# A change to a kernel

A Trainium2 kernel in Tile for eight cores. Each change is traced through the code before it is run; then its result is given, and at the end why.

## The inputs

From the reference program:

~~~python
kernel_name = 'mk_prb_d1_jaxref_r8_0222c1'
~~~

The reference program's inputs, by name, type and shape, before any split over the cores:

~~~text
L0_attn_q_input: bfloat16 [4, 512, 256]
L0_attn_Wq: bfloat16 [256, 256]
L0_attn_bq: bfloat16 [256]
L0_attn_Wk: bfloat16 [16, 256]
L0_attn_bk: bfloat16 [16]
L0_attn_Wv: bfloat16 [16, 256]
L0_attn_bv: bfloat16 [16]
L0_attn_Wo: bfloat16 [256, 256]
L0_attn_bo: bfloat16 [256]
L0_ffn_w_router: bfloat16 [256, 32]
L0_ffn_corr_bias: bfloat16 [32]
L0_ffn_gate_w: bfloat16 [32, 256, 176]
L0_ffn_up_w: bfloat16 [32, 256, 176]
L0_ffn_down_w: bfloat16 [32, 176, 256]
L0_ffn_sh_gate_w: bfloat16 [256, 352]
L0_ffn_sh_up_w: bfloat16 [256, 352]
L0_ffn_sh_down_w: bfloat16 [352, 256]
~~~

## The kernel

This version passes the check below.

~~~python
import concourse.bass as bass
import concourse.tile as tile
from concourse import mybir
from concourse.masks import make_identity
BF = mybir.dt.bfloat16
F32 = mybir.dt.float32
ALU = mybir.AluOpType
ACT = mybir.ActivationFunctionType
AX = mybir.AxisListType
T = 512
NT = 4
D = 256
E = 32
EL = 16
M = 176
NH = 8
JG = 11
JR = 2 * JG
JT = JR + 2
SPEC = 2
SAFE2 = 4900.0
ALL8 = [list(range(8))]
PE, DVE, ACTE, POOL = (mybir.EngineType.PE, mybir.EngineType.DVE, mybir.EngineType.Activation, mybir.EngineType.Pool)
def input_shard_spec():
    b = ("core_a", "core_b")
    return {
        "L0_attn_q_input": (b, None, None),
        "L0_attn_Wq": ("hbm", None),
        "L0_attn_bq": ("hbm",),
        "L0_attn_Wo": (None, "hbm"),
        "L0_ffn_gate_w": ("hbm", None, None),
        "L0_ffn_up_w": ("hbm", None, None),
        "L0_ffn_down_w": ("hbm", None, None),
        "L0_ffn_sh_gate_w": (None, "hbm"),
        "L0_ffn_sh_up_w": (None, "hbm"),
        "L0_ffn_sh_down_w": ("hbm", None),
    }
def kernel(tc, ins, outs):
    nc = tc.nc
    out = outs[0]
    x_d = ins["L0_attn_q_input"]
    with (
        tc.sbuf_pool(name="const", bufs=1) as cp,
        tc.sbuf_pool(name="wts", bufs=1) as wp,
        tc.sbuf_pool(name="act", bufs=1) as ap,
        tc.sbuf_pool(name="small", bufs=1) as sp,
        tc.sbuf_pool(name="work", bufs=4) as kp,
        tc.manual_schedule(),
    ):
        x_sb = ap.tile([128, NT, D], BF, name="x_sb")
        xr = x_d[0, :, :].rearrange("(n p) d -> p n d", p=128)
        nc.sync.dma_start(out=x_sb[:, 0:2, :], in_=xr[:, 0:2, :])
        nc.scalar.dma_start(out=x_sb[:, 2:4, :], in_=xr[:, 2:4, :])
        wq_sb = wp.tile([128, D], BF, name="wq_sb")
        nc.scalar.dma_start(out=wq_sb[:], in_=ins["L0_attn_Wq"][:, :])
        wr = wp.tile([128, 2, E], BF, name="wr")
        nc.sync.dma_start(out=wr[:], in_=ins["L0_ffn_w_router"][:, :].rearrange("(p k) e -> p k e", k=2))
        wkv_sb = wp.tile([32, D], BF, name="wkv_sb")
        nc.sync.dma_start(out=wkv_sb[0:16, :], in_=ins["L0_attn_Wk"][:, :])
        nc.sync.dma_start(out=wkv_sb[16:32, :], in_=ins["L0_attn_Wv"][:, :])
        wqT = wp.tile([128, 2, 2, 4, 32], BF, name="wqT")
        wkT = wp.tile([128, 2, 4, 32], BF, name="wkT")
        wvT = wp.tile([128, 2, 17], BF, name="wvT")
        bq_r = wp.tile([1, 2, 4, 32], BF, name="bq_r")
        bk_r = wp.tile([1, 4, 32], BF, name="bk_r")
        bv_r = wp.tile([1, 17], BF, name="bv_r")
        ones = cp.tile([128, 128], BF, name="ones")
        eps = sp.tile([128, 1], F32, name="eps")
        nc.vector.memset(ones[:], 1.0)
        nc.vector.memset(wqT[:], 0.0)
        nc.vector.memset(bq_r[:], 0.0)
        nc.vector.memset(bk_r[:], 0.0)
        nc.vector.memset(bv_r[:], 1.0)
        nc.vector.memset(bk_r[:, :, 16:17], 1.0)
        nc.vector.memset(eps[:], 1e-5)
        nc.vector.memset(wkT[:], 0.0)
        nc.vector.memset(wvT[:], 0.0)
        nc.scalar.preload_act_table_set("natural_log_exp_and_others")
        nc.sync.dma_start(out=bq_r[:, :, :, 0:16], in_=ins["L0_attn_bq"][:].rearrange("(o s j d) -> o (s j) d", o=1, s=2, j=4))
        nc.sync.dma_start(out=bk_r[:, :, 0:16], in_=ins["L0_attn_bk"][:].unsqueeze(0).unsqueeze(0).broadcast_to([1, 4, 16]))
        nc.sync.dma_start(out=bv_r[:, 0:16], in_=ins["L0_attn_bv"][:].unsqueeze(0))
        ident = cp.tile([128, 128], BF, name="ident")
        make_identity(nc, ident[:])
        mneg = cp.tile([128, 128], BF, name="mneg")
        nc.gpsimd.memset(mneg[:], 0.0)
        nc.gpsimd.affine_select(out=mneg[:], in_=mneg[:], pattern=[[1, 128]], base=0, channel_multiplier=-1,
                                compare_op=ALU.is_gt, fill=-1e30)
        kz = ap.tile([128, 4, T], BF, name="kz")
        nc.gpsimd.memset(kz[:], 0.0)
        nmask = cp.tile([128, 128], F32, name="nmask")
        nc.gpsimd.memset(nmask[:], 0.0)
        nc.gpsimd.affine_select(out=nmask[:], in_=nmask[:], pattern=[[-1, 128]], base=0, channel_multiplier=1,
                                compare_op=ALU.is_gt, fill=-1e30)
        mpad = ap.tile([128, NT, 2, 4, 32], BF, name="mpad")
        nc.gpsimd.memset(mpad[:], 0.0)
        gw = wp.tile([128, 2, EL + 1, M], BF, name="gw")
        uw = wp.tile([128, 2, EL + 1, M], BF, name="uw")
        dw = wp.tile([128, JT, D], BF, name="dw")
        cbias = wp.tile([128, E], BF, name="cbias")
        nc.sync.dma_start(out=cbias[:], in_=ins["L0_ffn_corr_bias"][:].partition_broadcast(128))
        nc.sync.dma_start(out=gw[:, :, EL, :], in_=ins["L0_ffn_sh_gate_w"][:, :].rearrange("(p k) m -> p k m", k=2))
        nc.sync.dma_start(out=uw[:, :, EL, :], in_=ins["L0_ffn_sh_up_w"][:, :].rearrange("(p k) m -> p k m", k=2))
        wo_sb = wp.tile([128, 2, 128], BF, name="wo_sb")
        bo_b = wp.tile([128, D], BF, name="bo_b")
        for g in range(2):
            for w, nm in ((gw, "L0_ffn_gate_w"), (uw, "L0_ffn_up_w")):
                for k in range(2):
                    nc.sync.dma_start(out=w[:, k, g * 8 : (g + 1) * 8, :],
                                      in_=ins[nm][g * 8 : (g + 1) * 8, :, :].rearrange("e (p k) m -> k p e m", k=2)[k])
            if g == 0:
                nc.sync.dma_start(out=wo_sb[:], in_=ins["L0_attn_Wo"][:, :].rearrange("(n p) h -> p n h", p=128))
                nc.sync.dma_start(out=bo_b[:], in_=ins["L0_attn_bo"][:].partition_broadcast(128))
        for g in range(2):
            nc.sync.dma_start(out=dw[:, g * JG : (g + 1) * JG, :],
                              in_=ins["L0_ffn_down_w"][g * 8 : (g + 1) * 8, :, :].rearrange("e m h -> (e m) h").rearrange("(p j) h -> p j h", j=JG))
        nc.sync.dma_start(out=dw[:, JR, :], in_=ins["L0_ffn_sh_down_w"][0:128, :])
        nc.sync.dma_start(out=dw[0:48, JR + 1, :], in_=ins["L0_ffn_sh_down_w"][128:176, :])
        pid = nc.gpsimd.partition_id()
        e_lo = (pid % 2) * EL
        stats = sp.tile([128, NT, 6], F32, name="stats")
        mv = sp.tile([128, NT, 2], F32, name="mv")
        rstd = sp.tile([128, NT], F32, name="rstd")
        xn = ap.tile([128, NT, D], BF, name="xn")
        xnT = ap.tile([128, 2, T], BF, name="xnT")
        xT = ap.tile([128, 2, T], BF, name="xT")
        qT = ap.tile([128, 2, T], BF, name="qT")
        sq = ap.tile([128, 3, T], BF, name="sq")
        v1 = ap.tile([128, NT, 17], BF, name="v1")
        woT = wp.tile([128, D], BF, name="woT")
        bcol = sp.tile([128, 3], F32, name="bcol")
        hsel = sp.tile([128, 4], BF, name="hsel")
        bcol4 = sp.tile([128, 2], F32, name="bcol4")
        lgs = sp.tile([128, NT + 1, E], F32, name="lgs")
        flag = sp.tile([128, 1], mybir.dt.int32, name="flag")
        at = ap.tile([128, NT, 128], BF, name="at")
        hT = ap.tile([128, JT, T], BF, name="hT")
        cB = ap.tile([128, 2, T], BF, name="cB")
        mrow = sp.tile([128, NT, NH], F32, name="mrow")
        with tc.psum_pool(name="ps_tr", bufs=2) as pt, tc.psum_pool(name="ps_pj", bufs=1) as pj:
            warm = pt.tile([128, T], F32, name="warm", tag="tr")
            wz = wqT[:, 0:2].rearrange("p k s j d -> p (k s j d)")
            def warmup(n):
                for i in range(n):
                    nc.tensor.matmul(warm[:], lhsT=ones[:], rhs=wz, start=True, stop=True)
            for m in range(2):
                for n in (2 * m, 2 * m + 1):
                    nc.vector.bn_stats(out=stats[:, n, :], in_=x_sb[:, n, :])
                for n in (2 * m, 2 * m + 1):
                    nc.vector.bn_aggr(out=mv[:, n, :], in_=stats[:, n, :])
            for m in range(2):
                r2 = rstd[:, 2 * m : 2 * m + 2]
                nc.scalar.activation(out=r2, in_=mv[:, 2 * m : 2 * m + 2, 1], func=ACT.Ln, bias=eps[:])
                nc.scalar.activation(out=r2, in_=r2, func=ACT.Exp, scale=-0.5)
            warmup(5)
            def xt(n):
                t = pt.tile([128, 2, 128], BF, name="xtp", tag="xt")
                for k in range(2):
                    nc.tensor.transpose(t[:, k, :], x_sb[:, n, k::2], ident[:])
                nc.scalar.copy(out=xT[:, :, n * 128 : (n + 1) * 128], in_=t[:])
            for n in range(4):
                xt(n)
            for k in range(2):
                t = pt.tile([128, 160], BF, name="tp", tag="tr")
                nc.tensor.transpose(t[:, 0:128], wq_sb[:, k::2], ident[:])
                nc.tensor.transpose(t[:, 128:160], wkv_sb[:, k::2], ident[0:32, 0:32])
                nc.vector.tensor_copy(out=wqT[:, k, :, :, 0:16], in_=t[:, 0:128].rearrange("p (s j d) -> p s j d", s=2, j=4))
                nc.vector.tensor_copy(out=wkT[:, k, :, 0:16], in_=t[:, 128:144].unsqueeze(1).broadcast_to([128, 4, 16]))
                nc.vector.tensor_copy(out=wvT[:, k, 0:16], in_=t[:, 144:160])
            for n in range(NT):
                nc.vector.tensor_scalar(out=xn[:, n, :], in0=x_sb[:, n, :], scalar1=mv[:, n, 0:1], scalar2=rstd[:, n : n + 1],
                                        op0=ALU.subtract, op1=ALU.mult)
            lg = pj.tile([128, NT + 1, E], F32, name="lg", tag="lg")
            b_ps = pj.tile([128, 3], F32, name="b_ps", tag="k")
            for s in range(2):
                nc.tensor.matmul(b_ps[:, s : s + 1], lhsT=bq_r[:, s, :, :].rearrange("o j d -> o (j d)"), rhs=ones[0:1, 0:1], start=True, stop=True)
            nc.tensor.matmul(b_ps[:, 2:3], lhsT=bk_r[:].rearrange("o j d -> o (j d)"), rhs=ones[0:1, 0:1], start=True, stop=True)
            nc.vector.tensor_copy(out=bcol[:], in_=b_ps[:])
            nc.vector.tensor_scalar(out=bcol4[:], in0=bcol[:, 0:2], scalar1=0.25, scalar2=None, op0=ALU.mult)
            for k in range(2):
                nc.tensor.matmul(lg[:, NT, :], lhsT=ones[:], rhs=wr[:, k, :], start=(k == 0), stop=(k == 1))
            for n in range(NT):
                for k in range(2):
                    nc.tensor.matmul(lg[:, n, :], lhsT=xT[:, k, n * 128 : (n + 1) * 128], rhs=wr[:, k, :], start=(k == 0), stop=(k == 1))
            for n in range(NT):
                t = pt.tile([128, 2, 128], BF, name="xntp", tag="tr")
                for k in range(2):
                    nc.tensor.transpose(t[:, k, :], xn[:, n, k::2], ident[:])
                (nc.scalar.copy if n % 2 else nc.vector.tensor_copy)(out=xnT[:, :, n * 128 : (n + 1) * 128], in_=t[:])
            k_ps = pj.tile([128, T], F32, name="k_ps", tag="k")
            for k in range(2):
                nc.tensor.matmul(k_ps[:], lhsT=wkT[:, k, :, :].rearrange("p j d -> p (j d)"), rhs=xnT[:, k, :], start=(k == 0), stop=(k == 1))
            q_ps = []
            for s in range(2):
                t = pt.tile([128, T], F32, name="q_ps", tag="xt")
                q_ps.append(t)
                for k in range(2):
                    nc.tensor.matmul(t[:], lhsT=wqT[:, k, s, :, :].rearrange("p j d -> p (j d)"), rhs=xnT[:, k, :], start=(k == 0), stop=(k == 1))
            def kcopy(j):
                p = slice(32 * j, 32 * j + 32)
                nc.vector.tensor_scalar(out=kz[p, j, :], in0=k_ps[p, :], scalar1=bcol[p, 2:3], scalar2=None, op0=ALU.add)
            def qcopy(s):
                nc.vector.tensor_scalar(out=qT[:, s, :], in0=q_ps[s][:], scalar1=bcol[:, s : s + 1], scalar2=0.25, op0=ALU.add, op1=ALU.mult)
            kcopy(0)
            nc.scalar.activation(out=sq[:, 2, :], in_=k_ps[:], func=ACT.Square, bias=bcol[:, 2:3])
            qcopy(0)
            for s in range(2):
                nc.scalar.activation(out=sq[:, s, :], in_=q_ps[s][:], func=ACT.Square, scale=0.25, bias=bcol4[:, s : s + 1])
            kcopy(1)
            v_ps = pt.tile([128, NT, 17], F32, name="v_ps", tag="tr")
            for n in range(NT):
                for k in range(2):
                    nc.tensor.matmul(v_ps[:, n, :], lhsT=xnT[:, k, n * 128 : (n + 1) * 128], rhs=wvT[:, k, :], start=(k == 0), stop=False)
                nc.tensor.matmul(v_ps[:, n, :], lhsT=ones[0:1, :], rhs=bv_r[:], start=False, stop=True)
            with nc.allow_low_precision("0 / 1 sums"):
                nc.vector.tensor_reduce(out=hsel[:], in_=ident[:].rearrange("p (j d) -> p j d", d=32), axis=AX.X, op=ALU.add)
            kcopy(2)
            qcopy(1)
            kcopy(3)
            nc.vector.tensor_copy(out=v1[:], in_=v_ps[:])
            nc.vector.tensor_copy(out=lgs[:], in_=lg[:])
        with tc.psum_pool(name="ps_st", bufs=2) as pst, tc.psum_pool(name="ps_o", bufs=2) as po:
            LOC = (0, 512, 1024, 896)
            def scores(h):
                s, j = h // 4, h % 4
                st = pst.tile([128, 1536], F32, name="st", tag="st")
                for sb in (0, 1, 3, 2):
                    c, w = LOC[sb], T - 128 * sb
                    nc.tensor.matmul(st[:, c : c + w], lhsT=kz[:, j, sb * 128 : (sb + 1) * 128], rhs=qT[:, s, sb * 128 : T],
                                     start=True, stop=False, skip_group_check=True)
                    nc.tensor.matmul(st[:, c : c + 128], lhsT=ident[:], rhs=mneg[:], start=False, stop=True, skip_group_check=True)
                return st
            def expo(st, p):
                nc.scalar.activation(out=p[:], in_=st[:, 0:1280], func=ACT.Exp)
            def pv(h, p, o):
                for n in range(NT):
                    for sb in range(n + 1):
                        c = LOC[sb] + (n - sb) * 128
                        nc.tensor.matmul(o[:, h % 4, n, :], lhsT=p[:, c : c + 128], rhs=v1[:, sb, :], start=(sb == 0), stop=(sb == n))
            def norm(hg, o):
                den = kp.tile([128, 4, NT, 1], F32, name="den")
                nc.vector.tensor_scalar(out=den[:], in0=o[:, :, :, 16:17], scalar1=1e-37, scalar2=None, op0=ALU.max)
                nc.vector.reciprocal(out=den[:], in_=den[:])
                nc.vector.tensor_tensor(out=at[:, :, hg * 64 : (hg + 1) * 64].rearrange("p n (h d) -> p h n d", d=16), in0=o[:, :, :, 0:16],
                                        in1=den[:].broadcast_to([128, 4, NT, 16]), op=ALU.mult)
            def row_max():
                for n in range(NT):
                    w = (n + 1) * 128
                    for h in range(NH):
                        s, j = h // 4, h % 4
                        t = po.tile([128, T], F32, name="s_ps", tag="o")
                        nc.tensor.matmul(t[:, 0:w], lhsT=qT[:, s, n * 128 : (n + 1) * 128], rhs=kz[:, j, 0:w], start=True, stop=True)
                        nc.vector.tensor_tensor(out=t[:, w - 128 : w], in0=t[:, w - 128 : w], in1=nmask[:], op=ALU.add)
                        nc.vector.tensor_reduce(out=mrow[:, n, h : h + 1], in_=t[:, 0:w], axis=AX.X, op=ALU.max, negate=True)
                    if n == 0:
                        nc.vector.memset(mrow[0:1, 0, :], 0.0)
                    nc.vector.tensor_copy(out=mpad[:, n, :, :, 16:17], in_=mrow[:, n, :].rearrange("p (s j) -> p s j", s=2).unsqueeze(3))
                for s in range(2):
                    t = po.tile([128, T], BF, name="m_ps", tag="o")
                    for n in range(NT):
                        nc.tensor.transpose(t[:, n * 128 : (n + 1) * 128], mpad[:, n, s, :, :].rearrange("p j d -> p (j d)"), ident[:])
                    nc.vector.tensor_tensor(out=qT[:, s, :], in0=qT[:, s, :], in1=t[:], op=ALU.add)
            def bound():
                qn = po.tile([128, NT, 3, 4], F32, name="qn_ps", tag="o")
                for n in range(NT):
                    for s in (2, 0, 1):
                        nc.tensor.matmul(qn[:, n, s, :], lhsT=sq[:, s, n * 128 : (n + 1) * 128], rhs=hsel[:], start=True, stop=True)
                b2 = sp.tile([128, 2], BF, name="b2")
                nc.vector.tensor_reduce(out=b2[:, 0:1], in_=qn[:, :, 0:2, :], axis=AX.XYZ, op=ALU.max)
                nc.vector.tensor_reduce(out=b2[:, 1:2], in_=qn[:, :, 2, :], axis=AX.XY, op=ALU.max)
                br = po.tile([128, 2, 128], F32, name="br_ps", tag="o")
                for a in range(2):
                    nc.tensor.matmul(br[0:1, a, :], lhsT=b2[:, a : a + 1], rhs=ident[:], start=True, stop=True)
                b1 = sp.tile([128, 3], F32, name="b1")
                nc.vector.tensor_reduce(out=b1[0:1, 0:2], in_=br[0:1, :, :], axis=AX.X, op=ALU.max)
                nc.vector.tensor_tensor(out=b1[0:1, 2:3], in0=b1[0:1, 0:1], in1=b1[0:1, 1:2], op=ALU.mult)
                nc.vector.tensor_scalar(out=flag[0:1, :], in0=b1[0:1, 2:3], scalar1=SAFE2, scalar2=None, op0=ALU.is_le)
            p = {}
            def newp(h):
                p[h] = kp.tile([128, 1280], BF, name="pT", tag="p", bufs=5)
            r1 = sp.tile([128, NT, E], F32, name="r1")
            sc = sp.tile([128, NT, E], F32, name="sc")
            sfc = sp.tile([128, NT, E], F32, name="sfc")
            cmb = sp.tile([128, NT, EL], BF, name="cmb")
            def router_logits():
                nc.vector.tensor_tensor(out=r1[:], in0=lgs[:, NT, :].unsqueeze(1).broadcast_to([128, NT, E]),
                                        in1=mv[:, :, 0:1].broadcast_to([128, NT, E]), op=ALU.mult)
                nc.vector.tensor_tensor(out=r1[:], in0=lgs[:, 0:NT, :], in1=r1[:], op=ALU.subtract)
                nc.vector.tensor_tensor(out=r1[:], in0=r1[:], in1=rstd[:].unsqueeze(2).broadcast_to([128, NT, E]), op=ALU.mult)
            def router_select():
                nc.vector.tensor_scalar(out=sc[:], in0=sc[:], scalar1=1.0, scalar2=None, op0=ALU.add)
                nc.vector.reciprocal(out=sc[:], in_=sc[:])
                nc.vector.tensor_tensor(out=sfc[:], in0=sc[:], in1=cbias[:].unsqueeze(1).broadcast_to([128, NT, E]), op=ALU.add)
                v4 = sfc[:].rearrange("p n (g a b) -> p (n g) a b", a=2, b=2)
                mx = sp.tile([128, NT * 8, 2], F32, name="mx")
                mn = sp.tile([128, NT * 8, 2], F32, name="mn")
                gs = sp.tile([128, NT * 8], F32, name="gs")
                nc.vector.tensor_tensor(out=mx[:], in0=v4[:, :, :, 0], in1=v4[:, :, :, 1], op=ALU.max)
                nc.vector.tensor_tensor(out=mn[:], in0=v4[:, :, :, 0], in1=v4[:, :, :, 1], op=ALU.min)
                nc.vector.tensor_tensor(out=mn[:], in0=mx[:], in1=mn[:], op=ALU.add)
                nc.vector.tensor_tensor(out=gs[:], in0=mx[:, :, 0], in1=mx[:, :, 1], op=ALU.add)
                nc.vector.tensor_tensor(out=mn[:, :, 0], in0=mn[:, :, 0], in1=mn[:, :, 1], op=ALU.max)
                nc.vector.tensor_tensor(out=gs[:], in0=gs[:], in1=mn[:, :, 0], op=ALU.max)
                t8 = sp.tile([128, NT, 8], F32, name="t8")
                for n in range(NT):
                    nc.vector.max(out=t8[:, n, :], in_=gs[:, n * 8 : (n + 1) * 8])
                pen = sp.tile([128, NT, 8], F32, name="pen")
                gs3 = gs[:].rearrange("p (n g) -> p n g", g=8)
                nc.vector.tensor_tensor(out=pen[:], in0=gs3, in1=t8[:, :, 3:4].broadcast_to([128, NT, 8]), op=ALU.is_lt)
                msk = sp.tile([128, NT, E], F32, name="msk")
                nc.vector.scalar_tensor_tensor(
                    out=msk[:].rearrange("p n (g a) -> p (n g) a", a=4),
                    in0=pen[:].rearrange("p n g -> p (n g)").unsqueeze(2).broadcast_to([128, NT * 8, 4]), scalar=-1e30,
                    in1=sfc[:].rearrange("p n (g a) -> p (n g) a", a=4), op0=ALU.mult, op1=ALU.add)
                t8b = sp.tile([128, NT, 8], F32, name="t8b")
                for n in range(NT):
                    nc.vector.max(out=t8b[:, n, :], in_=msk[:, n, :])
                nc.vector.tensor_tensor(out=msk[:], in0=msk[:], in1=t8b[:, :, 5:6].broadcast_to([128, NT, E]), op=ALU.is_ge)
                nc.gpsimd.tensor_tensor(out=cmb[:], in0=msk[:, :, bass.ds(e_lo, EL)], in1=sc[:, :, bass.ds(e_lo, EL)], op=ALU.mult)
            st = {}
            for h in range(SPEC):
                newp(h)
                st[h] = scores(h)
                if h == 0:
                    bound()
                expo(st[h], p[h])
            router_logits()
            safe = nc.values_load(flag[0:1, 0:1], engines=(PE, DVE, ACTE), min_val=0, max_val=1)
            with tc.If(safe < 1):
                row_max()
                for h in range(SPEC):
                    expo(scores(h), p[h])
            o = None
            for h in range(SPEC, NH + SPEC):
                if h < NH:
                    newp(h)
                    st[h] = scores(h)
                    expo(st[h], p[h])
                if h == SPEC:
                    nc.scalar.activation(out=sc[:], in_=r1[:], func=ACT.Exp, scale=-1.0)
                    router_select()
                g = h - SPEC
                if g % 4 == 0:
                    o = po.tile([128, 4, NT, 17], F32, name="o_ps", tag="o")
                pv(g, p[g], o)
                if g % 4 == 3:
                    norm(g // 4, o)
        xb = ap.tile([128, NT, D], F32, name="xb")
        cx = sp.tile([128, NT, EL, 16], BF, name="cx")
        nc.gpsimd.tensor_copy(out=cx[:], in_=cmb[:].unsqueeze(3).broadcast_to([128, NT, EL, 16]))
        for n in range(NT):
            nc.gpsimd.tensor_tensor(out=xb[:, n, :], in0=x_sb[:, n, :], in1=bo_b[:], op=ALU.add)
        atT = ap.tile([128, NT, 128], BF, name="atT")
        po_sb = ap.tile([128, NT, D], BF, name="po_sb")
        every = ap.tile([128, NT, 8, D], BF, name="every")
        fin = ap.tile([128, NT, 4, D], BF, name="fin")
        out_r = out[:, :, :].rearrange("b (n p) d -> n p b d", p=128)
        def cols(w, jt, k):
            if jt < JR:
                g, j = divmod(jt, JG)
                return w[:, k, g * 8 : (g + 1) * 8, :].rearrange("p e m -> p (e m)")[:, j::JG]
            return w[:, k, EL, 0:128] if jt == JR else w[:, k, EL, 128:176]
        with tc.psum_pool(name="ps_gu", bufs=7) as pg, tc.psum_pool(name="ps_x", bufs=1) as px:
            def rows(jt):
                r = 128 if jt < JT - 1 else 48
                g = pg.tile([128, T], F32, name="g_ps", tag="gu")
                for k in range(2):
                    nc.tensor.matmul(g[0:r, :], lhsT=cols(gw, jt, k), rhs=xnT[:, k, :], start=(k == 0), stop=(k == 1))
                u = pg.tile([128, T], F32, name="u_ps", tag="gu")
                for k in range(2):
                    nc.tensor.matmul(u[0:r, :], lhsT=cols(uw, jt, k), rhs=xnT[:, k, :], start=(k == 0), stop=(k == 1))
                sg = kp.tile([128, T], BF, name="sg")
                nc.scalar.activation(out=sg[0:r, :], in_=g[0:r, :], func=ACT.Silu)
                nc.vector.tensor_tensor(out=hT[0:r, jt, :], in0=u[0:r, :], in1=sg[0:r, :], op=ALU.mult)
            def weigh(j0, j1):
                n = j1 - j0
                nc.vector.tensor_tensor(out=hT[:, j0:j1, :], in0=hT[:, j0:j1, :],
                                        in1=cB[:, j0 // JG, :].unsqueeze(1).broadcast_to([128, n, T]), op=ALU.mult)
            rows(JR)
            rows(JR + 1)
            for jt in range(JR):
                rows(jt)
                if jt == 0:
                    t = px.tile([128, D], BF, name="tpo", tag="x")
                    for k in range(2):
                        nc.tensor.transpose(t[:, k * 128 : (k + 1) * 128], wo_sb[:, k, :], ident[:])
                    nc.scalar.copy(out=woT[:], in_=t[:])
                if jt in (1, 2):
                    t = px.tile([128, T], BF, name="cb_ps", tag="x")
                    for n in range(NT):
                        nc.tensor.transpose(t[:, n * 128 : (n + 1) * 128],
                                            cx[:, n, (jt - 1) * 8 : jt * 8, :].rearrange("p e r -> p (e r)"), ident[:])
                    nc.scalar.copy(out=cB[:, jt - 1, :], in_=t[:])
                if jt == 3:
                    t = px.tile([128, T], BF, name="at_ps", tag="x")
                    for n in range(NT):
                        nc.tensor.transpose(t[:, n * 128 : (n + 1) * 128], at[:, n, :], ident[:])
                    nc.scalar.copy(out=atT[:].rearrange("p n t -> p (n t)"), in_=t[:])
                j = jt % JG
                if j in (3, 5, 7, 9):
                    weigh(jt - 3, jt - 1)
                if j == 10:
                    weigh(jt - 2, jt)
                    weigh(jt, jt + 1)
            with tc.collective(replica_groups=ALL8, shared_outs=[every[:]], sems=4) as cc:
                def finish(n):
                    cc.wait_inc(cc.sems[n], 16, acquire=[every[:, n, :, :]])
                    ev = every[:, n, :, :].rearrange("p (b two) d -> p b two d", two=2)
                    nc.vector.tensor_tensor(out=fin[:, n, :, :], in0=ev[:, :, 0, :], in1=ev[:, :, 1, :], op=ALU.add)
                    nc.sync.dma_start(out=out_r[n], in_=fin[:, n, :, :])
                for n in range(NT):
                    ts = slice(n * 128, (n + 1) * 128)
                    y = pg.tile([128, D], F32, name="y_ps", tag="gu")
                    nc.tensor.matmul(y[:], lhsT=atT[:, n, :], rhs=woT[:], start=True, stop=False)
                    for i, jt in enumerate((JR, JR + 1, *range(JR))):
                        r = 128 if jt < JT - 1 else 48
                        nc.tensor.matmul(y[:], lhsT=hT[0:r, jt, ts], rhs=dw[0:r, jt, :], start=False, stop=(i == JT - 1))
                    nc.vector.scalar_tensor_tensor(out=po_sb[:, n, :], in0=xb[:, n, :], scalar=0.5, in1=y[:], op0=ALU.mult, op1=ALU.add)
                    cc.remote_dma_broadcast_einops(every[:, n, :, :], po_sb[:, n, :], remote_sem=cc.sems[n], repeat="R p f -> S p R f")
                    if n:
                        finish(n - 1)
                finish(NT - 1)
~~~

## The check

Each version is built for the chip and then run in the instruction-level simulator with its race detector on. The run must end, and the outputs must be finite and agree with the reference within bounds. A version can fail by a data race, a semaphore race, a deadlock, NaN or inf, wrong values, a read of memory that it has not written, or a refusal by the build. The simulator fills memory that was never written with NaN and refuses most reads of bytes that still belong to an earlier tile. Tile gives a tile its slot at its first write; tiles of one tag take their slots in the order in which the code first writes them, while other ready work may be reordered; a deadlock over slots is found when the kernel is built. The race detector takes semaphore waits and drains, with what follows from them, as order. Queue order serves between TensorE's matmuls and transposes, except in the row-tile case below; on another engine it does not order a compute instruction's write after an earlier compute instruction's read, whatever the distance. It also counts as data races, when nothing orders them, two engines on one PSUM bank and 32-partition quadrant, reads included; two matmuls from different row tiles of one tiling mode into one bank and quadrant; and two Pool instructions in which different Q7 cores both read or both write the same 16 partitions, the cores being counted from each operand's start partition. A wait on an engine's compute instruction covers its earlier compute instructions. Most reads of SBUF or PSUM bytes last written under another tensor's name are refused, padding included.

## Change 1, to the kernel above

~~~diff
--- before.py
+++ after.py
@@ -49,15 +49,15 @@
     ):
         x_sb = ap.tile([128, NT, D], BF, name="x_sb")
         xr = x_d[0, :, :].rearrange("(n p) d -> p n d", p=128)
+        nc.scalar.preload_act_table_set("natural_log_exp_and_others")
         nc.sync.dma_start(out=x_sb[:, 0:2, :], in_=xr[:, 0:2, :])
-        nc.scalar.dma_start(out=x_sb[:, 2:4, :], in_=xr[:, 2:4, :])
+        nc.gpsimd.dma_start(out=x_sb[:, 2:4, :], in_=xr[:, 2:4, :])
         wq_sb = wp.tile([128, D], BF, name="wq_sb")
-        nc.scalar.dma_start(out=wq_sb[:], in_=ins["L0_attn_Wq"][:, :])
-        wr = wp.tile([128, 2, E], BF, name="wr")
-        nc.sync.dma_start(out=wr[:], in_=ins["L0_ffn_w_router"][:, :].rearrange("(p k) e -> p k e", k=2))
+        nc.sync.dma_start(out=wq_sb[:], in_=ins["L0_attn_Wq"][:, :])
         wkv_sb = wp.tile([32, D], BF, name="wkv_sb")
         nc.sync.dma_start(out=wkv_sb[0:16, :], in_=ins["L0_attn_Wk"][:, :])
         nc.sync.dma_start(out=wkv_sb[16:32, :], in_=ins["L0_attn_Wv"][:, :])
+        wr = wp.tile([128, 2, E], BF, name="wr")
         wqT = wp.tile([128, 2, 2, 4, 32], BF, name="wqT")
         wkT = wp.tile([128, 2, 4, 32], BF, name="wkT")
         wvT = wp.tile([128, 2, 17], BF, name="wvT")
@@ -75,16 +75,19 @@
         nc.vector.memset(eps[:], 1e-5)
         nc.vector.memset(wkT[:], 0.0)
         nc.vector.memset(wvT[:], 0.0)
-        nc.scalar.preload_act_table_set("natural_log_exp_and_others")
         nc.sync.dma_start(out=bq_r[:, :, :, 0:16], in_=ins["L0_attn_bq"][:].rearrange("(o s j d) -> o (s j) d", o=1, s=2, j=4))
         nc.sync.dma_start(out=bk_r[:, :, 0:16], in_=ins["L0_attn_bk"][:].unsqueeze(0).unsqueeze(0).broadcast_to([1, 4, 16]))
         nc.sync.dma_start(out=bv_r[:, 0:16], in_=ins["L0_attn_bv"][:].unsqueeze(0))
+        nc.sync.dma_start(out=wr[:], in_=ins["L0_ffn_w_router"][:, :].rearrange("(p k) e -> p k e", k=2))
         ident = cp.tile([128, 128], BF, name="ident")
         make_identity(nc, ident[:])
         mneg = cp.tile([128, 128], BF, name="mneg")
         nc.gpsimd.memset(mneg[:], 0.0)
         nc.gpsimd.affine_select(out=mneg[:], in_=mneg[:], pattern=[[1, 128]], base=0, channel_multiplier=-1,
                                 compare_op=ALU.is_gt, fill=-1e30)
+        hsel = sp.tile([128, 4], BF, name="hsel")
+        with nc.allow_low_precision("0 / 1 sums"):
+            nc.vector.tensor_reduce(out=hsel[:], in_=ident[:].rearrange("p (j d) -> p j d", d=32), axis=AX.X, op=ALU.add)
         kz = ap.tile([128, 4, T], BF, name="kz")
         nc.gpsimd.memset(kz[:], 0.0)
         nmask = cp.tile([128, 128], F32, name="nmask")
@@ -128,7 +131,6 @@
         v1 = ap.tile([128, NT, 17], BF, name="v1")
         woT = wp.tile([128, D], BF, name="woT")
         bcol = sp.tile([128, 3], F32, name="bcol")
-        hsel = sp.tile([128, 4], BF, name="hsel")
         bcol4 = sp.tile([128, 2], F32, name="bcol4")
         lgs = sp.tile([128, NT + 1, E], F32, name="lgs")
         flag = sp.tile([128, 1], mybir.dt.int32, name="flag")
@@ -136,89 +138,103 @@
         hT = ap.tile([128, JT, T], BF, name="hT")
         cB = ap.tile([128, 2, T], BF, name="cB")
         mrow = sp.tile([128, NT, NH], F32, name="mrow")
-        with tc.psum_pool(name="ps_tr", bufs=2) as pt, tc.psum_pool(name="ps_pj", bufs=1) as pj:
-            warm = pt.tile([128, T], F32, name="warm", tag="tr")
+        with tc.psum_pool(name="ps_p", bufs=1) as pp:
+            xt_ps = pp.tile([128, NT, 2, 128], BF, name="xt_ps")
+            w_ps = pp.tile([128, 2, 256], BF, name="w_ps")
+            xn_ps = pp.tile([128, NT, 2, 128], BF, name="xn_ps")
+            k_ps = pp.tile([128, T], F32, name="k_ps")
+            q_ps = [pp.tile([128, T], F32, name=f"q_ps{s}") for s in range(2)]
+            warm = pp.tile([128, T], F32, name="warm")
+            m_ps = pp.tile([128, T], F32, name="m_ps")
+            lg = m_ps[:, 0 : (NT + 1) * E].rearrange("p (n e) -> p n e", e=E)
+            v_ps = m_ps[:, 192 : 192 + NT * 17].rearrange("p (n d) -> p n d", d=17)
+            b_ps = m_ps[:, 300:303]
             wz = wqT[:, 0:2].rearrange("p k s j d -> p (k s j d)")
             def warmup(n):
                 for i in range(n):
-                    nc.tensor.matmul(warm[:], lhsT=ones[:], rhs=wz, start=True, stop=True)
+                    nc.tensor.matmul(warm[:], lhsT=ones[:], rhs=ones[:].unsqueeze(1).broadcast_to([128, 4, 128]), start=True, stop=True)
+            def xt(m):
+                for n in (2 * m, 2 * m + 1):
+                    for k in range(2):
+                        nc.tensor.transpose(xt_ps[:, n, k, :], x_sb[:, n, k::2], ident[:])
+            def xtcopy(m):
+                nc.scalar.copy(out=xT[:, :, m * 256 : (m + 1) * 256].rearrange("p k (n t) -> p n k t", n=2), in_=xt_ps[:, 2 * m : 2 * m + 2])
+            def rs(m):
+                r2 = rstd[:, 2 * m : 2 * m + 2]
+                nc.scalar.activation(out=r2, in_=mv[:, 2 * m : 2 * m + 2, 1], func=ACT.Ln, bias=eps[:])
+                nc.scalar.activation(out=r2, in_=r2, func=ACT.Exp, scale=-0.5)
+            def xnorm(m):
+                for n in (2 * m, 2 * m + 1):
+                    nc.vector.tensor_scalar(out=xn[:, n, :], in0=x_sb[:, n, :], scalar1=mv[:, n, 0:1], scalar2=rstd[:, n : n + 1],
+                                            op0=ALU.subtract, op1=ALU.mult)
+            def xnt(m):
+                for n in (2 * m, 2 * m + 1):
+                    for k in range(2):
+                        nc.tensor.transpose(xn_ps[:, n, k, :], xn[:, n, k::2], ident[:])
+                (nc.vector.tensor_copy if m else nc.scalar.copy)(
+                    out=xnT[:, :, m * 256 : (m + 1) * 256].rearrange("p k (n t) -> p n k t", n=2), in_=xn_ps[:, 2 * m : 2 * m + 2])
+            warmup(4)
             for m in range(2):
                 for n in (2 * m, 2 * m + 1):
                     nc.vector.bn_stats(out=stats[:, n, :], in_=x_sb[:, n, :])
                 for n in (2 * m, 2 * m + 1):
                     nc.vector.bn_aggr(out=mv[:, n, :], in_=stats[:, n, :])
-            for m in range(2):
-                r2 = rstd[:, 2 * m : 2 * m + 2]
-                nc.scalar.activation(out=r2, in_=mv[:, 2 * m : 2 * m + 2, 1], func=ACT.Ln, bias=eps[:])
-                nc.scalar.activation(out=r2, in_=r2, func=ACT.Exp, scale=-0.5)
-            warmup(5)
-            def xt(n):
-                t = pt.tile([128, 2, 128], BF, name="xtp", tag="xt")
-                for k in range(2):
-                    nc.tensor.transpose(t[:, k, :], x_sb[:, n, k::2], ident[:])
-                nc.scalar.copy(out=xT[:, :, n * 128 : (n + 1) * 128], in_=t[:])
-            for n in range(4):
-                xt(n)
+            xt(0)
+            rs(0)
+            xtcopy(0)
+            warmup(1)
             for k in range(2):
-                t = pt.tile([128, 160], BF, name="tp", tag="tr")
-                nc.tensor.transpose(t[:, 0:128], wq_sb[:, k::2], ident[:])
-                nc.tensor.transpose(t[:, 128:160], wkv_sb[:, k::2], ident[0:32, 0:32])
-                nc.vector.tensor_copy(out=wqT[:, k, :, :, 0:16], in_=t[:, 0:128].rearrange("p (s j d) -> p s j d", s=2, j=4))
-                nc.vector.tensor_copy(out=wkT[:, k, :, 0:16], in_=t[:, 128:144].unsqueeze(1).broadcast_to([128, 4, 16]))
-                nc.vector.tensor_copy(out=wvT[:, k, 0:16], in_=t[:, 144:160])
-            for n in range(NT):
-                nc.vector.tensor_scalar(out=xn[:, n, :], in0=x_sb[:, n, :], scalar1=mv[:, n, 0:1], scalar2=rstd[:, n : n + 1],
-                                        op0=ALU.subtract, op1=ALU.mult)
-            lg = pj.tile([128, NT + 1, E], F32, name="lg", tag="lg")
-            b_ps = pj.tile([128, 3], F32, name="b_ps", tag="k")
+                nc.tensor.transpose(w_ps[:, k, 0:128], wq_sb[:, k::2], ident[:])
+                nc.tensor.transpose(w_ps[:, k, 128:160], wkv_sb[:, k::2], ident[0:32, 0:32])
+            xt(1)
+            rs(1)
+            xnorm(0)
+            nc.scalar.copy(out=wkT[:, :, :, 0:16], in_=w_ps[:, :, 128:144].unsqueeze(2).broadcast_to([128, 2, 4, 16]))
+            xnorm(1)
+            warmup(2)
+            xnt(0)
+            nc.vector.tensor_copy(out=wqT[:, :, :, :, 0:16].rearrange("p k s j d -> p k (s j) d"),
+                                  in_=w_ps[:, :, 0:128].rearrange("p k (a d) -> p k a d", d=16))
+            nc.vector.tensor_copy(out=wvT[:, :, 0:16], in_=w_ps[:, :, 144:160])
             for s in range(2):
                 nc.tensor.matmul(b_ps[:, s : s + 1], lhsT=bq_r[:, s, :, :].rearrange("o j d -> o (j d)"), rhs=ones[0:1, 0:1], start=True, stop=True)
             nc.tensor.matmul(b_ps[:, 2:3], lhsT=bk_r[:].rearrange("o j d -> o (j d)"), rhs=ones[0:1, 0:1], start=True, stop=True)
-            nc.vector.tensor_copy(out=bcol[:], in_=b_ps[:])
-            nc.vector.tensor_scalar(out=bcol4[:], in0=bcol[:, 0:2], scalar1=0.25, scalar2=None, op0=ALU.mult)
+            xnt(1)
+            warmup(1)
+            xtcopy(1)
+            nc.scalar.copy(out=bcol[:], in_=b_ps)
+            nc.scalar.activation(out=bcol4[:], in_=b_ps[:, 0:2], func=ACT.Copy, scale=0.25)
+            for k in range(2):
+                nc.tensor.matmul(k_ps[:], lhsT=wkT[:, k, :, :].rearrange("p j d -> p (j d)"), rhs=xnT[:, k, :], start=(k == 0), stop=(k == 1))
+            for s in range(2):
+                for k in range(2):
+                    nc.tensor.matmul(q_ps[s][:], lhsT=wqT[:, k, s, :, :].rearrange("p j d -> p (j d)"), rhs=xnT[:, k, :], start=(k == 0), stop=(k == 1))
+            def kcopy(j, eng):
+                p = slice(32 * j, 32 * j + 32)
+                eng.tensor_scalar(out=kz[p, j, :], in0=k_ps[p, :], scalar1=bcol[p, 2:3], scalar2=None, op0=ALU.add)
+            def qcopy(s):
+                nc.vector.tensor_scalar(out=qT[:, s, :], in0=q_ps[s][:], scalar1=bcol[:, s : s + 1], scalar2=0.25, op0=ALU.add, op1=ALU.mult)
+            kcopy(0, nc.vector)
+            nc.scalar.activation(out=sq[:, 2, :], in_=k_ps[:], func=ACT.Square, bias=bcol[:, 2:3])
+            qcopy(0)
+            kcopy(1, nc.gpsimd)
+            kcopy(2, nc.gpsimd)
+            kcopy(3, nc.gpsimd)
+            for s in range(2):
+                nc.scalar.activation(out=sq[:, s, :], in_=q_ps[s][:], func=ACT.Square, scale=0.25, bias=bcol4[:, s : s + 1])
+            qcopy(1)
+            for n in range(NT):
+                for k in range(2):
+                    nc.tensor.matmul(v_ps[:, n, :], lhsT=xnT[:, k, n * 128 : (n + 1) * 128], rhs=wvT[:, k, :], start=(k == 0), stop=False)
+                nc.tensor.matmul(v_ps[:, n, :], lhsT=ones[0:1, :], rhs=bv_r[:], start=False, stop=True)
             for k in range(2):
                 nc.tensor.matmul(lg[:, NT, :], lhsT=ones[:], rhs=wr[:, k, :], start=(k == 0), stop=(k == 1))
             for n in range(NT):
                 for k in range(2):
                     nc.tensor.matmul(lg[:, n, :], lhsT=xT[:, k, n * 128 : (n + 1) * 128], rhs=wr[:, k, :], start=(k == 0), stop=(k == 1))
-            for n in range(NT):
-                t = pt.tile([128, 2, 128], BF, name="xntp", tag="tr")
-                for k in range(2):
-                    nc.tensor.transpose(t[:, k, :], xn[:, n, k::2], ident[:])
-                (nc.scalar.copy if n % 2 else nc.vector.tensor_copy)(out=xnT[:, :, n * 128 : (n + 1) * 128], in_=t[:])
-            k_ps = pj.tile([128, T], F32, name="k_ps", tag="k")
-            for k in range(2):
-                nc.tensor.matmul(k_ps[:], lhsT=wkT[:, k, :, :].rearrange("p j d -> p (j d)"), rhs=xnT[:, k, :], start=(k == 0), stop=(k == 1))
-            q_ps = []
-            for s in range(2):
-                t = pt.tile([128, T], F32, name="q_ps", tag="xt")
-                q_ps.append(t)
-                for k in range(2):
-                    nc.tensor.matmul(t[:], lhsT=wqT[:, k, s, :, :].rearrange("p j d -> p (j d)"), rhs=xnT[:, k, :], start=(k == 0), stop=(k == 1))
-            def kcopy(j):
-                p = slice(32 * j, 32 * j + 32)
-                nc.vector.tensor_scalar(out=kz[p, j, :], in0=k_ps[p, :], scalar1=bcol[p, 2:3], scalar2=None, op0=ALU.add)
-            def qcopy(s):
-                nc.vector.tensor_scalar(out=qT[:, s, :], in0=q_ps[s][:], scalar1=bcol[:, s : s + 1], scalar2=0.25, op0=ALU.add, op1=ALU.mult)
-            kcopy(0)
-            nc.scalar.activation(out=sq[:, 2, :], in_=k_ps[:], func=ACT.Square, bias=bcol[:, 2:3])
-            qcopy(0)
-            for s in range(2):
-                nc.scalar.activation(out=sq[:, s, :], in_=q_ps[s][:], func=ACT.Square, scale=0.25, bias=bcol4[:, s : s + 1])
-            kcopy(1)
-            v_ps = pt.tile([128, NT, 17], F32, name="v_ps", tag="tr")
-            for n in range(NT):
-                for k in range(2):
-                    nc.tensor.matmul(v_ps[:, n, :], lhsT=xnT[:, k, n * 128 : (n + 1) * 128], rhs=wvT[:, k, :], start=(k == 0), stop=False)
-                nc.tensor.matmul(v_ps[:, n, :], lhsT=ones[0:1, :], rhs=bv_r[:], start=False, stop=True)
-            with nc.allow_low_precision("0 / 1 sums"):
-                nc.vector.tensor_reduce(out=hsel[:], in_=ident[:].rearrange("p (j d) -> p j d", d=32), axis=AX.X, op=ALU.add)
-            kcopy(2)
-            qcopy(1)
-            kcopy(3)
-            nc.vector.tensor_copy(out=v1[:], in_=v_ps[:])
-            nc.vector.tensor_copy(out=lgs[:], in_=lg[:])
-        with tc.psum_pool(name="ps_st", bufs=2) as pst, tc.psum_pool(name="ps_o", bufs=2) as po:
+            nc.scalar.copy(out=v1[:], in_=v_ps)
+            nc.scalar.copy(out=lgs[:], in_=lg)
+        with tc.psum_pool(name="ps_st", bufs=2, reuse_waits="tile") as pst, tc.psum_pool(name="ps_o", bufs=2, reuse_waits="tile") as po:
             LOC = (0, 512, 1024, 896)
             def scores(h):
                 s, j = h // 4, h % 4
@@ -321,9 +337,9 @@
                 newp(h)
                 st[h] = scores(h)
                 if h == 0:
+                    router_logits()
                     bound()
                 expo(st[h], p[h])
-            router_logits()
             safe = nc.values_load(flag[0:1, 0:1], engines=(PE, DVE, ACTE), min_val=0, max_val=1)
             with tc.If(safe < 1):
                 row_max()
@@ -359,7 +375,7 @@
                 g, j = divmod(jt, JG)
                 return w[:, k, g * 8 : (g + 1) * 8, :].rearrange("p e m -> p (e m)")[:, j::JG]
             return w[:, k, EL, 0:128] if jt == JR else w[:, k, EL, 128:176]
-        with tc.psum_pool(name="ps_gu", bufs=7) as pg, tc.psum_pool(name="ps_x", bufs=1) as px:
+        with tc.psum_pool(name="ps_gu", bufs=7, reuse_waits="tile") as pg, tc.psum_pool(name="ps_x", bufs=1, reuse_waits="tile") as px:
             def rows(jt):
                 r = 128 if jt < JT - 1 else 48
                 g = pg.tile([128, T], F32, name="g_ps", tag="gu")
~~~

### Trace

1. The diff in order.
 - Hunk 1: the activation preload moves ahead of the loads. The second half of `x_sb` moves from the scalar to the gpsimd queue, `wq_sb` moves to sync, and the `wr` load moves later.
 - Hunk 2: the old preload goes, the `wr` load comes after the bias loads, and `hsel` is declared and reduced from `ident` right after `mneg`.
 - Hunk 3: the old `hsel` declaration is removed.
 - Hunk 4: two PSUM pools become one pool `ps_p`, bufs=1, with eight named tiles. `lg`, `v_ps` and `b_ps` become views of `m_ps`. The projection phase is reordered, and `kcopy` takes an engine.
 - Hunk 5: `ps_st` and `ps_o` get `reuse_waits="tile"`.
 - Hunk 6: `router_logits()` moves into the h == 0 trip, before `bound()`.
 - Hunk 7: `ps_gu` and `ps_x` get `reuse_waits="tile"`.

2. Hunk 1: could a load lose its writer? `x_sb[:, 2:4, :]` is written by `nc.gpsimd.dma_start`, with BF on both sides and no cast or transpose. The Trainium skill's DMA page allows a plain copy from the GpSimd queue. `wq_sb` is still filled before its first reader, `nc.tensor.transpose(w_ps[:, k, 0:128], wq_sb[:, k::2], ident[:])`. `wr` is written in hunk 2 and first read by `nc.tensor.matmul(lg[:, NT, :], ...)`, far below. Tile tracks these read-after-write pairs.

3. Hunks 2 and 3: `hsel` reads `ident`, which `make_identity(nc, ident[:])` finishes in the lines above. The reduce keeps its `allow_low_precision` wrapper. Input [128, 4, 32] reduces on X to [128, 4], which is the shape of `hsel`. The only reader is `bound()`, later. The pool `sp` is open at that point, and the tile is only declared earlier, so space is unchanged.

4. Hunk 4, PSUM space. `xt_ps` is 4*2*128*2 = 2048 bytes, one bank. `w_ps` is 2*256*2 = 1024 bytes, padded to one bank. `xn_ps` is one, `k_ps` one, `q_ps0` and `q_ps1` two, `warm` one and `m_ps` one. The total is 8 banks of 8, so the pool fits exactly. With bufs=1 and distinct names there is no slot rotation and hence no slot wait inside the pool.

5. Hunk 4, the views in `m_ps`. `lg` covers columns 0 to 159 (5*32), `v_ps` covers 192 to 259 (4*17) and `b_ps` covers 300 to 302. They are disjoint inside 512 columns. Could one group's `start=True` spoil another? The flag clears bits over the whole bank but leaves data. The three `b_ps` matmuls are each single and closed. In the `v_ps` loop, n = 0 issues k=0 start, k=1, then the bias row with stop, before n = 1 starts; n = 2 and n = 3 repeat that. `lg[:, NT, :]` issues k=0 then k=1, and then n = 0..3 follow likewise. No group is open when another starts, so the sums survive. The scalar copies of `b_ps` share the bank with later TensorE writes, and Tile serializes same-bank pairs of two engines.

6. Hunk 4, warmup and the x path. `warmup` now takes `ones[:].unsqueeze(1).broadcast_to([128, 4, 128])` as rhs, 512 columns into `warm[:]`, with `ones` memset earlier. `xt(0)` transposes n = 0, 1 and `xtcopy(0)` writes columns 0 to 255 of each k of `xT`, viewed as p n k t, from `xt_ps[:, 0:2]`, shape [128, 2, 2, 128] on both sides. For m = 1 the columns are 256 to 511 from `xt_ps[:, 2:4]`. `xnt(m)` does the same for `xnT`; m = 0 copies on scalar and m = 1 on vector. Every column is written before the `k_ps` matmul reads `xnT[:, k, :]`.

7. Hunk 4, weights. `wkT[:, :, :, 0:16]` is [128, 2, 4, 16]; the source `w_ps[:, :, 128:144].unsqueeze(2)` broadcasts to the same shape. The `wqT` output, p k (s j) d, is [128, 2, 8, 16], and the source 128 columns split into a=8, d=16. `wvT` takes 144:160. Only columns 0 to 159 of each k in `w_ps` are written, and only those are read. The remaining zeros of `wqT` and `wkT` come from the memsets kept in hunk 2. `bcol4` becomes a scalar Copy with scale 0.25 from PSUM, which ScalarE may read.

8. Hunk 4, `kcopy`. The lines are `def kcopy(j, eng)` with `eng.tensor_scalar(out=kz[p, j, :], in0=k_ps[p, :], scalar1=bcol[p, 2:3], ...)`. The trips are `kcopy(0, nc.vector)`, then `kcopy(1, nc.gpsimd)`, `kcopy(2, nc.gpsimd)`, `kcopy(3, nc.gpsimd)`. Is each operand legal for its engine? For j = 0, p is 0:32 on VectorE, which reads PSUM. For j = 1, p is 32:64 on GpSimd, the output `kz` and the scalar `bcol` are SBUF, and `in0` is `k_ps`. `k_ps = pp.tile([128, T], F32, name="k_ps")` comes from `tc.psum_pool(name="ps_p", bufs=1)`, so it lies in PSUM. j = 2 (64:96) and j = 3 (96:128) are the same.

9. Can anything route that read elsewhere? The engine is named explicitly as `nc.gpsimd`, not `nc.any`, so there is no engine choice to make. The Trainium skill's PSUM page says GpSimd has no PSUM port at all, and that a GpSimd operation with a PSUM operand fails the back end's verifier. The suspicion holds: these three instructions are illegal in every schedule, and the condition is static.

10. Hunks 5 and 7: what `reuse_waits="tile"` changes is not printed, so its effect on bank handover from `ps_p` to `ps_st` cannot be settled here. Any resulting race would appear only in a run.

11. Hunk 6: `router_logits` reads `lgs`, `mv` and `rstd`, all written before the pool `ps_st` opens, and writes `r1`, first read by the Exp at h == SPEC. `r1` is declared above the loop. This closes.

12. Weighing. The GpSimd read of `k_ps` in `kcopy(1..3, nc.gpsimd)` is certain and needs no run; the only other open point, the reuse waits, would come later and is merely possible. The forecast is that the build refuses the kernel over a PSUM operand on GpSimd.

Verdict before the run: the build refuses it (chance of passing: 2 in 100).

### Result

The version was refused by the build.

~~~text
ValueError: I-282 (InstTensorScalarPtr): ins[0], tensor 'k_ps_212', is in PSUM, which the Pool engine (nc.gpsimd) cannot read or write, and the compiler refuses it. Issue this instruction on nc.vector or nc.scalar, or give it a tensor in SBUF
~~~

## Trying a fix

Steps 8 and 9 found this fault. The message's Pool instruction is a `kcopy` call given `nc.gpsimd`, and its `ins[0]`, tensor 'k_ps_212', is `k_ps`. All three such calls need an engine that reaches PSUM; VectorE already runs `kcopy(0, nc.vector)` in the same form.

~~~diff
--- before.py
+++ after.py
@@ -218,7 +218,7 @@
             nc.scalar.activation(out=sq[:, 2, :], in_=k_ps[:], func=ACT.Square, bias=bcol[:, 2:3])
             qcopy(0)
-            kcopy(1, nc.gpsimd)
-            kcopy(2, nc.gpsimd)
-            kcopy(3, nc.gpsimd)
+            kcopy(1, nc.vector)
+            kcopy(2, nc.vector)
+            kcopy(3, nc.vector)
             for s in range(2):
                 nc.scalar.activation(out=sq[:, s, :], in_=q_ps[s][:], func=ACT.Square, scale=0.25, bias=bcol4[:, s : s + 1])
~~~

With all four copies on VectorE, no Pool instruction names a PSUM tensor, and bias and output partitions stay matched. No tile is added, so `ps_p` stays at 8 banks. The copies wait only on `k_ps`, `bcol` and the `kz` memset, all issued earlier, so no cycle arises. The remaining risk is what the refusal hid: the bank handover under `reuse_waits="tile"` and the groups sharing `m_ps`. Both look sound from the printed code, so a pass is likelier. Chance of passing: 82 in 100.

The patched version passed the check.

The run confirms that no operand is refused once the three copies run on VectorE; the patched version was not run on a chip. The patch cures the fault and gives up the move of three copies to Pool. ScalarE, which reads PSUM, was another place for them. The forecast's "wait only on `k_ps`, `bcol` and the `kz` memset" is false: `kcopy(1, nc.vector)` also follows the ScalarE Square on the bank of `k_ps`, issued earlier.

## Why change 1 failed

The deciding rule is in the message, and the Trainium skill's PSUM page says the same: GpSimd has no access to PSUM, and the back end's verifier refuses a GpSimd operation with a PSUM operand. Before the change, `kcopy(j)` took no engine and ran all four copies on `nc.vector`, which reads PSUM.

On a chip. The build refuses this version, so no program exists and nothing reaches a chip.

The trace in hindsight. The real cause was reached. Steps 8 and 9 decided it, the first by following the operand to its pool, the second by closing off any rerouting. Recounted, the eight PSUM tiles do make 8 banks, columns 0 to 159, 192 to 259 and 300 to 302 of `m_ps` are disjoint, and the copy shapes match. Three slips do not touch the verdict. The diff has six hunks where step 1 counts seven, since the `ps_st` line closes its fourth hunk. The `wqT` memset that step 7 places in hunk 2 is an unchanged line between hunks 1 and 2. Step 11 has `r1` first read by the Exp, but `router_logits` itself reads it earlier.

Step 10 left the effect of `reuse_waits="tile"` open because its meaning is not printed. The patched version keeps it on all four pools and passed, so no race from it showed in the check; no run tested those lines alone.

To carry over. When a change passes the engine as an argument or moves a copy to `nc.gpsimd`, trace every operand of that instruction back to its pool; one PSUM operand is enough for a refusal.
